# A change to a kernel

A Trainium2 kernel in raw Bass. Each change is traced through the code before it is run; then its result is given, and at the end why.

## The inputs

From the reference program:

~~~python
kernel_name = 'mk_dlrm_tower_d1_rec_r8_4e80d6'
~~~

The reference program's inputs, by name, type and shape:

~~~text
dense_ctx: float32 [512, 16]
ids: int32 [512, 39]
tbl_0: float32 [1000, 16]
tbl_1: float32 [125000, 16]
tbl_2: float32 [125000, 16]
tbl_3: float32 [1250, 16]
tbl_4: float32 [12500, 16]
tbl_5: float32 [12500, 16]
tbl_6: float32 [12500, 16]
tbl_7: float32 [1000, 16]
tbl_8: float32 [12500, 16]
tbl_9: float32 [1000, 16]
tbl_10: float32 [1000, 16]
tbl_11: float32 [12500, 16]
tbl_12: float32 [125000, 16]
tbl_13: float32 [1000, 16]
tbl_14: float32 [12500, 16]
tbl_15: float32 [1250, 16]
tbl_16: float32 [125000, 16]
tbl_17: float32 [1250, 16]
tbl_18: float32 [1000, 16]
tbl_19: float32 [1000, 16]
tbl_20: float32 [12500, 16]
tbl_21: float32 [1000, 16]
tbl_22: float32 [1250, 16]
tbl_23: float32 [1250, 16]
tbl_24: float32 [125000, 16]
tbl_25: float32 [1250, 16]
tbl_26: float32 [1000, 16]
tbl_27: float32 [12500, 16]
tbl_28: float32 [1250, 16]
tbl_29: float32 [1000, 16]
tbl_30: float32 [12500, 16]
tbl_31: float32 [1000, 16]
tbl_32: float32 [1250, 16]
tbl_33: float32 [12500, 16]
tbl_34: float32 [125000, 16]
tbl_35: float32 [125000, 16]
tbl_36: float32 [1250, 16]
tbl_37: float32 [1000, 16]
tbl_38: float32 [1250, 16]
W_top1: float32 [400, 512]
b_top1: float32 [512]
W_top2: float32 [512, 256]
b_top2: float32 [256]
W_top3: float32 [256, 1]
L0_rec_f0: float32 [1521, 128]
L0_rec_f1: float32 [4992, 128]
L0_rec_f2: float32 [4992, 128]
~~~

## The kernel

This version passes the check below. Parts that the changes do not touch are left out, as marked.

~~~python
from contextlib import ExitStack
import concourse.bass as bass
from concourse import mybir
F32 = mybir.dt.float32
F32R = mybir.dt.float32r
I32 = mybir.dt.int32
ALU = mybir.AluOpType
ACT = mybir.ActivationFunctionType
AX = mybir.AxisListType
B, F, D = 512, 39, 16
M = 128
BB = 32
NBLK = B // BB
COLS = BB * D
TILES = 4
TB = BB // TILES
SHIFTS = (F + 1) // 2
SPT = 3
L0T = -(-SHIFTS // SPT)
ROWS = SPT * F
FPC = 4
CH = -(-F // FPC)
GF = 4
NG = -(-F // GF)
FX = F + 1
# ... lines 26 to 30 left out
SLOTS = max(p.count("a") for p in PATTERN)
# ... lines 32 to 40 left out
SECOND_Z0_AT = {(2, 0): [0, 1], (2, 1): [2], (2, 2): [3, 4], (2, 3): [5, 6]}
FIRST_LOW_AT = {(0, 2): 1, (1, 0): 2, (1, 1): 3}
TFPC = 16
# ... lines 44 to 49 stand in the diff
HIGHS, LOWS = 4, 4
ZH_AT = {(0, 0): 3, (0, 4): 4, (1, 2): 5, (1, 3): 6}
ZH_EARLY_AT = {(2, 2): 0, (2, 5): 1, (3, 5): 2}
# ... lines 53 to 61 left out
PIECES = [(0, 2), (2, 4), (4, L0T)]
# ... lines 63 to 72 left out
assert W2_EARLY % W2_CHUNK == 0 and W2_RING * W2_CHUNK * M + L2_RING * B <= F * M
def on_pool(f):
    return f % 4 == 3
def turn(f, pool):
    return sum(on_pool(i) == pool for i in range(f + 1))
def rows_of(k):
# ... lines 79 to 89 stand in the diff
    H1T, H2T = wt1.shape[1] // 128, wt2.shape[1] // 128
    with ExitStack() as ctx:
        def sb(name, shape, dt=F32):
            return ctx.enter_context(nc.sbuf_tensor(name, shape, dt))
        def sem(name):
            return ctx.enter_context(nc.semaphore(name))
        w1h = sb("w1h", [128, F * M], F32R)
        w1l = sb("w1l", [128, F * M], F32R)
        w0s = sb("w0s", [128, L0T, M])
        wt1_sb = sb("wt1_sb", [128, 4, H1T * 128])
# ... lines 100 to 106 stand in the diff
        ids_sb = sb("ids_sb", [128, NBLK * CH + 2 * TGATHERS], I32)
        base_sb = ids_sb[:, (NBLK - 1) * CH:NBLK * CH]
        tile_ids = ids_sb[:, NBLK * CH:NBLK * CH + TGATHERS]
        tile_base = ids_sb[:, NBLK * CH + TGATHERS:NBLK * CH + 2 * TGATHERS]
        idx = sb("idx", [128, CH], I32)
        idx_tiles = sb("idx_tiles", [128, TGATHERS], I32)
        idx_first = sb("idx_first", [128, 2, CH], I32)
        emb = sb("emb", [128, CH, D])
        emb_tiles = sb("emb_tiles", [128, TGATHERS, D])
        emb_first = sb("emb_first", [128, 2, CH, D])
        x0t = sb("x0t", [128, COLS])
        pairs = sb("pairs", [128, L0T, COLS])
        z0h = sb("z0h", [128, HIGHS * COLS], F32R)
        z0l = sb("z0l", [128, LOWS * COLS], F32R)
        x1h = sb("x1h", [128, COLS], F32R)
        x1l = sb("x1l", [128, COLS], F32R)
        x0c = sb("x0c", [128, TILES, FX])
        parts = sb("parts", [128, 2, SLOTS, GF * M])
        cur1 = sb("cur1", [128, 2, M])
        x0d = sb("x0d", [128, 2, TB, FX])
        gram = sb("gram", [128, FX, B])
        s0 = sb("s0", [128, B])
        graw = gram[:, :, :].rearrange("p f b -> p (f b)")
        w1raw = graw[:, 0:F * M]
        w0braw = graw[:, F * M:F * M + L0T * M].rearrange("p (t m) -> p t m", m=M)
        w2early = pairs[:, :, :].rearrange("p t n -> p (t n)")
        w2late = parts[:, 0, 0:3, :].rearrange("p k n -> p (k n)")[:, 0:(F - W2_EARLY) * M]
# ... lines 134 to 141 stand in the diff
        def low_slot(i):
            return z0l[0:rows_of(i), COLS * (i % LOWS):COLS * (i % LOWS) + COLS]
        def lanes(w, j):
            at = 2 * M * (j // 2) + j % 2
            return w[:, at:at + 2 * M - 1:2]
        def w2_slot(w, i):
            at = M * W2_CHUNK * (i % W2_RING)
            return w[:, at:at + M * (W2_CHUNKS[i][1] - W2_CHUNKS[i][0])]
# ... lines 150 to 155 stand in the diff
            return w2late[:, M * (a - W2_EARLY):M * (b - W2_EARLY)]
        psd = [ctx.enter_context(nc.psum_tensor(f"psd{i}", [128, 512], F32)) for i in range(D_RING)]
        psa = [ctx.enter_context(nc.psum_tensor(f"psa{i}", [128, 512], F32)) for i in range(A_RING)]
# ... lines 159 to 166 stand in the diff
        w1l_ready = sem("w1l_ready")
        ones_ready = sem("ones_ready")
# ... lines 169 to 184 left out
        l0_steps = sem("l0_steps")
        tr_done = sem("tr_done")
        s0_summed = sem("s0_summed")
# ... lines 188 to 200 left out
        w2l_dve = sem("w2l_dve")
        gh_ready = sem("gh_ready")
# ... lines 203 to 209 stand in the diff
        h2_ready = sem("h2_ready")
        y_done = sem("y_done")
# ... lines 212 to 215 left out
        def _(sp):
            def rows_at(row, parts, n):
                return bass.AP(scr_rows.tensor, row * COLS, [[D, parts], [FPC * COLS, n], [1, D]])
            def rows_to_dram(b):
                if b in (1, 3):
                    src = emb_first[:, b // 2, :, :]
                    sp.wait_ge(gathered_first[b // 2], 16 * CH)
                else:
                    src = emb
                    sp.wait_ge(gathered, 16 * CH * (1 if b == 2 else b - 2))
                if b > 1:
                    for done, n in zip(loaded, PIECE_DMAS):
                        sp.wait_ge(done, 16 * n * (b - 1))
                sp.dma_start(rows_at(0, 128, CH - 1), src[:, 0:CH - 1, :]).then_inc(scr_written, 16)
                sp.dma_start(rows_at(FPC * (CH - 1), LAST, 1), src[0:LAST, CH - 1:CH, :]).then_inc(scr_written, 16)
                sp.dma_start(rows_at(F, 128, SHIFTS // FPC), src[:, 0:SHIFTS // FPC, :]).then_inc(scr_written, 16)
            def load_rows(b):
                sp.wait_ge(scr_written, 16 * SCR_DMAS * b)
                for i, (first, end) in enumerate(PIECES):
                    sp.wait_ge(l0_steps, L0T * (b - 1) + end)
                    for k in range(SPT):
                        n = min(end, len(range(k, SHIFTS, SPT))) - first
                        src = bass.AP(scr_rows.tensor, (k + SPT * first) * COLS, [[COLS, F], [SPT * COLS, n], [1, COLS]])
                        sp.dma_start(pairs[F * k:F * k + F, first:first + n, :], src).then_inc(loaded[i], 16)
                    if i == 0:
                        if b == 1:
                            sp.wait_ge(z0_first, 2 * TILES)
                            sp.wait_ge(tr_first, TILES)
                        else:
                            sp.wait_ge(z0_ready, L0T * (b - 1))
                            sp.wait_ge(tr_done, b - 1)
                        for k in range(SPT):
                            sp.dma_start(x0t[F * k:F * k + F, :], scr_rows[0:F, :]).then_inc(loaded[0], 16)
            def first_rows_to_dram(t):
                sp.wait_ge(gathered_tile[t], 16 * TCH)
                src = emb_tiles[:, TCH * t:TCH * t + TCH, :]
                row = [[D, 128], [TFPC * TB * D, TCH - 1], [1, D]]
                at = t * (F + SHIFTS) * TB * D
                sp.dma_start(bass.AP(scr_first.tensor, at, row), src[:, 0:TCH - 1, :]).then_inc(first_written[t], 16)
                last = TB * (F - TFPC * (TCH - 1))
                sp.dma_start(bass.AP(scr_first.tensor, at + TFPC * (TCH - 1) * TB * D, [[D, last], [1, D]]),
                             src[0:last, TCH - 1, :]).then_inc(first_written[t], 16)
                sp.dma_start(bass.AP(scr_first.tensor, at + F * TB * D, [[D, 128], [1, D]]),
                             src[:, 0, :]).then_inc(first_written[t], 16)
                rest = TB * (SHIFTS - TFPC)
                sp.dma_start(bass.AP(scr_first.tensor, at + (F + TFPC) * TB * D, [[D, rest], [1, D]]),
                             src[0:rest, 1, :]).then_inc(first_written[t], 16)
            def load_first_rows(t):
                sp.wait_ge(first_written[t], 16 * FIRST_WRITES)
                at = t * (F + SHIFTS) * TB * D
                c = slice(128 * t, 128 * t + 128)
                src = bass.AP(scr_first.tensor, at, [[0, SPT], [TB * D, F], [1, TB * D]])
                sp.dma_start(x0t[0:ROWS, c], src).then_inc(first_loaded[t], 16)
                for k in range(SPT):
                    n = len(range(k, SHIFTS, SPT))
                    src = bass.AP(scr_first.tensor, at + k * TB * D, [[TB * D, F], [SPT * TB * D, n], [1, TB * D]])
                    sp.dma_start(pairs[F * k:F * k + F, 0:n, c], src).then_inc(first_loaded[t], 16)
            sp.dma_start(ids_sb[:, :], ids).then_inc(ids_in, 16)
# ... lines 274 to 278 left out
            for b in range(1, NBLK):
                rows_to_dram(b)
# ... lines 281 to 291 stand in the diff
            sp.dma_start(wt2_sb, wt2.rearrange("(k p) n -> p k n", p=128)).then_inc(wt2_in, 16)
            sp.wait_ge(y_ready, 1)
            sp.dma_start(out.rearrange("b o -> o b"), y_sb[:, :]).then_inc(stored, 16)
            sp.wait_ge(stored, 16)
        @block.gpsimd
        def _(pool):
            def row_numbers(b, at):
                pool.wait_ge(scr_written, 16 * SCR_DMAS * (b - 1))
                pool.tensor_tensor(idx[:, :], ids_sb[:, at], base_sb, ALU.add).then_inc(idx_ready, 1)
            def gather_early(i, c):
                n = BB * min(FPC, F - FPC * c)
                pool.indirect_dma_start(emb_first[0:n, i, c, :], None, tables,
                                        bass.IndirectOffsetOnAxis(idx_first[0:n, i, c:c + 1], 0)
                                        ).then_inc(gathered_first[i], 16)
            def gather(c):
                n = BB * min(FPC, F - FPC * c)
                pool.indirect_dma_start(emb[0:n, c, :], None, tables,
                                        bass.IndirectOffsetOnAxis(idx[0:n, c:c + 1], 0)).then_inc(gathered, 16)
            def z0(b, k):
# ... lines 311 to 313 left out
                rows = F * len(range(SPT * k, min(SPT * k + SPT, SHIFTS)))
                pool.tensor_tensor(pairs[0:rows, k, :], x0t[0:rows, :], pairs[0:rows, k, :], ALU.mult).then_inc(z0_ready, 1)
            def pair_low_part(b, k):
                i = SPLIT.index(k)
                pool.wait_ge(z0h_ready, (b - 2) * NS + i + 1)
                if i >= LOWS:
                    pool.wait_ge(l0_steps, L0T * b + SPLIT[i - LOWS] + 1)
                elif not fresh(b):
                    pool.wait_ge(l0_steps, L0T * b)
                pool.tensor_tensor(low_slot(i), pairs[0:rows_of(k), k, :], high_slot(i).bitcast(F32),
                                   ALU.subtract).then_inc(z0l_ready, 1)
            def spread(b, t):
                T = b * TILES + t
                pool.wait_ge(x0c_ready, T + 1)
                if t >= 2 or not starts(b):
                    pool.wait_ge(g2_done, T - 1)
                pool.tensor_tensor(x0d[:, t % 2, :, :],
                                   x0c[:, t, :].unsqueeze(1).to_broadcast([128, TB, FX]),
                                   mask_sb[:, :].unsqueeze(2).to_broadcast([128, TB, FX]),
                                   ALU.mult).then_inc(x0d_ready, 1)
            def gather_tile(t, c):
                n = TB * min(TFPC, F - TFPC * c)
                i = TCH * t + c
                pool.indirect_dma_start(emb_tiles[0:n, i, :], None, tables,
# ... lines 338 to 360 left out
            def block_of(b, ahead, ahead2, gather_ahead, at=None):
# ... lines 362 to 365 left out
                if gather_ahead:
                    row_numbers(b + 3, at)
# ... lines 368 to 371 left out
                spread(b, 0)
# ... lines 373 to 383 left out
                spread(b, 1)
# ... lines 385 to 390 left out
                spread(b, 2)
# ... lines 392 to 403 left out
                spread(b, 3)
# ... lines 405 to 408 left out
                    pair_low_part(b + 2, 1)
                if gather_ahead:
# ... lines 411 to 416 stand in the diff
            pool.wait_ge(idx_ready, 1)
            for t in range(TILES):
# ... lines 419 to 422 left out
            pool.tensor_tensor(idx[:, :], ids_sb[:, CH:2 * CH], base_sb, ALU.add).then_inc(idx_ready, 1)
            pool.wait_ge(idx_ready, 4)
# ... lines 425 to 437 stand in the diff
            for f in range(F):
                if on_pool(f):
                    pool.wait_ge(gh_ready, f + 1)
                    if f >= L2_RING:
# ... lines 442 to 447 stand in the diff
                dve.wait_ge(first_loaded[t], 16 * FIRST_LOADS)
                c = slice(128 * t, 128 * t + 128)
                dve.tensor_tensor(pairs[0:ROWS, 0:L0T - 1, c], pairs[0:ROWS, 0:L0T - 1, c],
                                  x0t[0:ROWS, c].unsqueeze(1).to_broadcast([ROWS, L0T - 1, 128]), ALU.mult).then_inc(z0_first, 1)
                rows = rows_of(L0T - 1)
                dve.tensor_tensor(pairs[0:rows, L0T - 1, c], x0t[0:rows, c], pairs[0:rows, L0T - 1, c], ALU.mult).then_inc(z0_first, 1)
            def z0_of_second(k):
# ... lines 455 to 457 left out
                rows = rows_of(k)
                dve.tensor_tensor(pairs[0:rows, k, :], x0t[0:rows, :], pairs[0:rows, k, :], ALU.mult).then_inc(z0_ready, 1)
            def low_part(b, t):
                dve.wait_ge(x1h_ready, b * TILES + t + 1)
                c = slice(128 * t, 128 * t + 128)
                dve.tensor_tensor(x1l[:, c], ps0[:, c], x1h[:, c].bitcast(F32), ALU.subtract).then_inc(x1l_ready, 1)
            def sum_cur0(b, at):
                dve.wait_ge(l0_steps, L0T * (b + 1))
                dve.tensor_reduce(s0[:, at], ps0[:, :].rearrange("p (b d) -> p b d", d=D), AX.X,
                                  ALU.add).then_inc(s0_summed, 1)
            def sum_half(t, first, end):
                terms = parts[:, t % 2, :, :].rearrange("p k (j m i) -> p m (k j) i", m=M, i=2)
                return dve.tensor_reduce(cur1[:, t % 2, first:end], terms[:, first:end, :, :], AX.XY, ALU.add)
            def finish_first_half(b, t):
                T = b * TILES + t
                dve.wait_ge(act_prods, b * NA + A_OFF[t + 1])
                dve.wait_ge(acc_steps, b * ND + D_OFF[t + 1])
                if t >= 2 or not starts(b):
                    dve.wait_ge(g2_done, T - 1)
# ... lines 477 to 479 left out
            def block_of(b, ahead, at=None):
                for t in range(TILES):
                    T = b * TILES + t
                    groups = [g for g in range(NG) if PATTERN[t][g] == "d"]
                    for n, g in enumerate(groups):
                        d = D_OFF[t] + n
                        y = psd[d % D_RING]
                        if n == 0:
                            dve.wait_ge(x0c_ready, T + 1)
                        dve.wait_ge(act_prods, b * NA + A_OFF[t] + n + 1)
                        dve.wait_ge(y_d, b * ND + d + 1)
                        for j in range(min(GF, F - GF * g)):
                            acc = lanes(parts[:, t % 2, n, :], j)
                            op = dve.scalar_tensor_tensor(acc, y[:, M * j:M * j + M],
                                                          x0c[:, t, GF * g + j:GF * g + j + 1], acc,
                                                          ALU.mult, ALU.add)
                        op.then_inc(acc_steps, 1)
                        if (t, n) == (0, 0) and not starts(b):
                            low_part(b, TILES - 1)
                        if n == 0 and (t or not starts(b)):
                            finish_second_half((t - 1) % TILES)
                        if starts(b) and (t, n) in FIRST_LOW_AT:
                            low_part(b, FIRST_LOW_AT[t, n])
                            if FIRST_LOW_AT[t, n] == TILES - 1:
                                sum_cur0(0, slice(0, BB))
                        if starts(b) and (t, n) in FIRST_Z0_AT:
                            z0_of_first(FIRST_Z0_AT[t, n])
                        if starts(b):
                            for k in SECOND_Z0_AT.get((t, n), []):
                                z0_of_second(k)
                        if ahead:
                            if (t, n) == (SUM_AT_FIRST if starts(b) else SUM_AT):
                                sum_cur0(b + 1, at)
                            low_at = LOW_AT_FIRST if starts(b) else LOW_AT
                            if (t, n) in low_at:
                                low_part(b + 1, low_at[t, n])
                    finish_first_half(b, t)
            dve.memset(w0braw[0:F, 0, :], 0.0).then_inc(w0_summed, 1)
            dve.wait_ge(w0_summed, 1)
            dve.wait_ge(w0_in, 48)
            dve.tensor_tensor(w0s[0:ROWS, :, :], w0s[0:ROWS, :, :], w0braw[0:ROWS, :, :], ALU.add).then_inc(w0_summed, 1)
            def w1_low(k):
                c = slice(k * (F * M // 3), (k + 1) * (F * M // 3))
                dve.wait_ge(w1h_ready, k + 1)
                dve.tensor_tensor(w1l[:, c], w1raw[:, c], w1h[:, c].bitcast(F32), ALU.subtract).then_inc(w1l_ready, 1)
# ... lines 525 to 527 left out
            dve.tensor_tensor(w0l[0:ROWS, :], split_w0, w0h[0:ROWS, :].bitcast(F32), ALU.subtract).then_inc(w0l_ready, 1)
# ... lines 529 to 532 left out
            block_of(0, True, slice(BB, 2 * BB))
            low_part(1, 1)
            low_part(1, 2)
            with dve.Fori(1, NBLK - 2) as b:
                block_of(b, True, bass.ds((b + 1) * BB, BB))
            block_of(NBLK - 2, True, slice((NBLK - 1) * BB, NBLK * BB))
            block_of(NBLK - 1, False)
            finish_second_half(TILES - 1)
            for f in range(F):
                for i in range(1, len(W2_CHUNKS)):
                    if f == (W2_CHUNKS[i - 1][0] - W2_AHEAD if i > 1 else 0):
# ... lines 544 to 546 left out
                        dve.tensor_tensor(w2_slot(w1l, i), w2_part(*W2_CHUNKS[i]), w2_slot(w1h, i).bitcast(F32),
                                          ALU.subtract).then_inc(w2l_dve, 1)
                if not on_pool(f):
                    dve.wait_ge(gh_ready, f + 1)
                    if f >= L2_RING:
# ... lines 552 to 557 stand in the diff
                i = SPLIT.index(k)
                act.wait_ge(z0_ready, (b - 1) * L0T + k + 1)
                if i >= HIGHS:
                    act.wait_ge(l0_steps, L0T * b + SPLIT[i - HIGHS] + 1)
                elif not fresh(b):
                    act.wait_ge(l0_steps, L0T * b)
                act.activation(high_slot(i), pairs[0:rows_of(k), k, :], ACT.Copy).then_inc(z0h_ready, 1)
            def high_part(b, t):
                c = slice(128 * t, 128 * t + 128)
                if starts(b) and t < TILES - 1:
                    act.wait_ge(l0_first, t + 1)
                elif starts(b):
                    act.wait_ge(l0_steps, L0T)
                elif t == 0:
                    act.wait_ge(l0_steps, L0T * (b + 1))
                    act.wait_ge(s0_summed, b + 1)
                else:
                    act.wait_ge(x1l_ready, b * TILES + t)
# ... lines 576 to 581 stand in the diff
                else:
                    act.wait_ge(tr_done, b)
                    act.wait_ge(acc_steps, (b - 1) * ND + D_OFF[t + 1])
                    act.wait_ge(act_prods, (b - 1) * NA + A_OFF[t + 1])
                    act.wait_ge(x0d_ready, (b - 1) * TILES + t + 1)
                act.activation(x0c[:, t, 0:F], pst[:, ROWS * t:ROWS * t + F], ACT.Copy).then_inc(x0c_ready, 1)
            def gram_out(T, at):
                act.wait_ge(g2_done, T + 1)
                act.activation(gram[:, :, at], psg[:, 0:TB * FX].rearrange("p (b f) -> p f b", f=FX),
                               ACT.Copy).then_inc(g2_copied, 1)
            def block_of(b, ahead, ahead2):
                for t in range(TILES):
                    T = b * TILES + t
                    groups = [g for g in range(NG) if PATTERN[t][g] == "a"]
                    for n, g in enumerate(groups):
                        a = A_OFF[t] + n
                        y = psa[a % A_RING]
                        act.wait_ge(y_a, b * NA + a + 1)
                        if n == 0:
                            act.wait_ge(x0c_ready, T + 1)
                            if t >= 2 or not starts(b):
                                act.wait_ge(c1_ready, T - 1)
                        dst = parts[:, t % 2, n, :]
                        for j in range(GF):
                            op = act.activation(lanes(dst, j), y[:, M * j:M * j + M], ACT.Copy,
                                                scale=x0c[:, t, GF * g + j:GF * g + j + 1])
                        op.then_inc(act_prods, 1)
                        if n == 1 and (t >= 2 or not starts(b)):
                            at = (slice((T - 2) * TB, (T - 1) * TB) if isinstance(T, int)
                                  else bass.ds((T - 2) * TB, TB))
                            gram_out(T - 2, at)
                        if ahead and not starts(b) and (t, n) in ZH_AT:
                            pair_high_part(b + 1, ZH_AT[t, n])
                        if ahead2 and not starts(b) and (t, n) in ZH_EARLY_AT:
                            pair_high_part(b + 2, ZH_EARLY_AT[t, n])
                        if t == 0 and n == 0 and not starts(b):
# ... lines 618 to 623 stand in the diff
                        if ahead:
                            high_at = HIGH_AT_FIRST if starts(b) else HIGH_AT
                            if (t, n) in high_at:
                                high_part(b + 1, high_at[t, n])
                            scalars_at = SCALARS_AT_FIRST if starts(b) else SCALARS_AT
                            if (t, n) in scalars_at:
                                scalars(b + 1, scalars_at[t, n])
            act.dma_start(w0s[0:ROWS, :, :], w0a).then_inc(w0_in, 16)
            act.dma_start(w0braw[F:ROWS, 0, :], w0b[F:ROWS, 0, :]).then_inc(w0_in, 16)
            act.dma_start(w0braw[0:ROWS, 1:L0T, :], w0b[:, 1:L0T, :]).then_inc(w0_in, 16)
            third = F * M // 3
            w1v = w1.rearrange("(f g) m -> g f m", g=128)
            w1raw_v = w1raw.rearrange("g (f m) -> g f m", m=M)
            for k in range(2):
                act.dma_start(w1raw_v[:, 13 * k:13 * k + 13, :], w1v[:, 13 * k:13 * k + 13, :]).then_inc(w1_in[k], 16)
# ... lines 639 to 645 stand in the diff
                c = slice(k * third, (k + 1) * third)
                act.wait_ge(w1_in[k], 16)
                act.activation(w1h[:, c], w1raw[:, c], ACT.Copy).then_inc(w1h_ready, 1)
# ... lines 649 to 651 left out
            act.activation(w0h[0:ROWS, :], split_w0, ACT.Copy).then_inc(w0h_ready, 1)
# ... lines 653 to 656 left out
            block_of(0, True, True)
# ... lines 658 to 662 left out
            with act.Fori(1, NBLK - 2) as b:
                block_of(b, True, True)
            block_of(NBLK - 2, True, False)
            block_of(NBLK - 1, False, False)
            def w2_high(i):
                if i >= W2_RING:
                    act.wait_ge(l2_steps, W2_CHUNKS[i - W2_RING][1])
                if W2_CHUNKS[i][0] == W2_EARLY:
                    act.wait_ge(w2b_in, 16)
                act.activation(w2_slot(w1h, i), w2_part(*W2_CHUNKS[i]), ACT.Copy).then_inc(w2h_ready, 1)
            act.wait_ge(y_a, NBLK * NA)
            act.wait_ge(y_d, NBLK * ND)
            act.wait_ge(w2a_in, 16)
            w2_high(0)
            for T in range(NBLK * TILES - 2, NBLK * TILES):
                gram_out(T, slice(T * TB, (T + 1) * TB))
                if T == NBLK * TILES - 2:
                    w2_high(1)
            act.wait_ge(g2_copied, NBLK * TILES)
            for f in range(F):
                for i in range(2, len(W2_CHUNKS)):
                    if f == W2_CHUNKS[i - 1][0] - W2_AHEAD:
                        w2_high(i)
# ... lines 686 to 698 stand in the diff
            act.wait_ge(y_done, 1)
            act.activation(y_sb[:, :], psg[0:1, :], ACT.Copy).then_inc(y_ready, 1)
        @block.tensor
        def _(pe):
            def layer0(b, k):
                if k == 0:
                    pe.wait_ge(x1l_ready, b * TILES)
                    if isinstance(b, int) and b == 1:
                        pe.wait_ge(s0_summed, 1)
                pe.wait_ge(z0_ready, (b - 1) * L0T + k + 1)
                if k in SPLIT and in_halves(b):
# ... lines 710 to 712 left out
                    w = slice(M * i, M * i + M)
                    pe.matmul(ps0[:, :], w0h[0:rows_of(k), w], high_slot(i), start=(k == 0), stop=False)
                    pe.matmul(ps0[:, :], w0h[0:rows_of(k), w], low_slot(i), start=False, stop=False)
                    pe.matmul(ps0[:, :], w0l[0:rows_of(k), w], high_slot(i), start=False, stop=(k == L0_END)).then_inc(l0_steps, 1)
                    return
                rows = F * len(range(SPT * k, min(SPT * k + SPT, SHIFTS)))
                pe.matmul(ps0[:, :], w0s[0:rows, k, :], pairs[0:rows, k, :], start=(k == 0), stop=(k == L0_END)).then_inc(l0_steps, 1)
            def first_tile(t):
# ... lines 721 to 724 left out
                c = slice(128 * t, 128 * t + 128)
                pe.transpose(pst[:, ROWS * t:ROWS * t + ROWS], x0t[0:ROWS, c], ident_sb[0:ROWS, :]).then_inc(tr_first, 1)
                for k in range(L0T):
                    pe.wait_ge(z0_first, 2 * t + (2 if k == L0T - 1 else 1))
                    rows = rows_of(k)
                    op = pe.matmul(ps0[:, c], w0s[0:rows, k, :], pairs[0:rows, k, c], start=(k == 0), stop=(k == L0_END))
                    if t == TILES - 1:
                        op.then_inc(l0_steps, 1)
                    elif k == L0_END:
                        op.then_inc(l0_first, 1)
            def turn_x0(b):
                pe.wait_ge(loaded[0], 16 * PIECE_DMAS[0] * b)
                pe.wait_ge(x0c_ready, b * TILES)
                for t in range(TILES):
                    op = pe.transpose(pst[:, ROWS * t:ROWS * t + ROWS], x0t[0:ROWS, 128 * t:128 * t + 128], ident_sb[0:ROWS, :])
                op.then_inc(tr_done, 1)
            def grams(T, t):
                pe.wait_ge(c1_ready, T + 1)
                pe.wait_ge(x0d_ready, T + 1)
                if not isinstance(T, int) or T > 0:
                    pe.wait_ge(g2_copied, T)
                pe.matmul(psg[:, 0:TB * FX], cur1[:, t % 2, :], x0d[:, t % 2, :, :].rearrange("p b f -> p (b f)"),
                          start=True, stop=True).then_inc(g2_done, 1)
            def block_of(b, ahead):
                for t in range(TILES):
                    T = b * TILES + t
                    d, a = D_OFF[t], A_OFF[t]
                    hi, lo = x1h[:, 128 * t:128 * t + 128], x1l[:, 128 * t:128 * t + 128]
                    pe.wait_ge(x1h_ready, T + 1)
                    for g in range(NG):
                        n = M * min(GF, F - GF * g)
                        c = slice(GF * M * g, GF * M * g + n)
                        if PATTERN[t][g] == "d":
                            y, full = psd[d % D_RING], y_d
                            if d >= D_RING or not starts(b):
                                pe.wait_ge(acc_steps, b * ND + d - D_RING + 1)
                            d += 1
                        else:
                            y, full = psa[a % A_RING], y_a
                            if a >= A_RING or not starts(b):
                                pe.wait_ge(act_prods, b * NA + a - A_RING + 1)
                            a += 1
                        if starts(b) and t == 0:
                            third = -(-(c.start + n) // (F * M // 3))
                            pe.wait_ge(w1h_ready, third)
                            pe.wait_ge(w1l_ready, third)
                        pe.matmul(y[:, 0:n], hi, w1h[:, c], start=True, stop=False)
                        pe.matmul(y[:, 0:n], hi, w1l[:, c], start=False, stop=False)
                        if g == 0:
                            pe.wait_ge(x1l_ready, T + 1)
                        pe.matmul(y[:, 0:n], lo, w1h[:, c], start=False, stop=True).then_inc(full, 1)
                        if ahead:
                            l0_at = L0_AT_FIRST if starts(b) else L0_AT
                            for k in l0_at.get((t, g), []):
                                layer0(b + 1, k)
                            if (t, g) == (TURN_AT_FIRST if starts(b) else TURN_AT):
                                turn_x0(b + 1)
                        if starts(b) and (t, g) in FIRST_AT:
                            first_tile(FIRST_AT[t, g])
                        if g == NG - 1 and (t or not starts(b)):
                            grams(T - 1, (t - 1) % TILES)
# ... lines 786 to 789 left out
            pe.wait_ge(ident_in, 16)
            first_tile(0)
            block_of(0, True)
            pe.wait_ge(w0l_ready, 1)
            with pe.Fori(1, NBLK - 2) as b:
# ... lines 795 to 812 stand in the diff
                if f == W2_CHUNKS[i][0]:
                    pe.wait_ge(w2h_ready, i + 1)
# ... lines 815 to 818 left out
                m = slice(M * (f % W2_CHUNK), M * (f % W2_CHUNK) + M)
                w_high, w_low = w2_slot(w1h, i)[:, m], w2_slot(w1l, i)[:, m]
                pe.wait_ge(gh_ready, f + 1)
                pe.matmul(psg[:, :], w_high, gram_slot(w1h, f), start=(f == 0), stop=False)
                pe.matmul(psg[:, :], w_low, gram_slot(w1h, f), start=False, stop=False)
                if on_pool(f):
                    pe.wait_ge(gl_pool, turn(f, True))
                else:
# ... lines 827 to 839 stand in the diff
                for m in range(H2T):
                    op = pe.matmul(psd[m][:, :], wt2_sb[:, k, 128 * m:128 * m + 128], h1[:, k, :],
                                   start=(k == 0), stop=(k == H1T - 1))
                    if k == H1T - 1:
                        op.then_inc(h2_done, 1)
            for k in range(H2T):
                pe.wait_ge(h2_ready, k + 1)
                op = pe.matmul(psg[0:1, :], wt3_sb[:, k:k + 1], h2[:, k, :], start=(k == 0), stop=(k == H2T - 1))
            op.then_inc(y_done, 1)
def kernel(**inputs):
    import numpy as np
# ... lines 851 to 853 left out
    arr = {k: np.asarray(v) for k, v in inputs.items()}
    tabs = [arr[f"tbl_{f}"] for f in range(F)]
    start = np.concatenate([[0], np.cumsum([t.shape[0] for t in tabs])])[:F]
    ids = np.concatenate([arr["ids"], arr["ids"][:, 0:CH * FPC - F]], axis=1)
    ids = ids[BB:].reshape(NBLK - 1, BB, CH, FPC).transpose(3, 1, 0, 2).reshape(128, (NBLK - 1) * CH)
    first_row = np.zeros(CH * FPC, np.int32)
    first_row[:F] = start
    base = np.repeat(first_row.reshape(CH, FPC).T, BB, axis=0)
    tile_ids = np.concatenate([arr["ids"][:BB], arr["ids"][:BB, 0:TCH * TFPC - F]], axis=1)
    tile_ids = tile_ids.reshape(TILES, TB, TCH, TFPC).transpose(3, 1, 0, 2).reshape(128, TGATHERS)
    tile_row = np.zeros(TCH * TFPC, np.int32)
    tile_row[:F] = start
    tile_base = np.tile(np.repeat(tile_row.reshape(TCH, TFPC).T, TB, axis=0), (1, TILES))
    f_of = np.arange(SPT * L0T * F).reshape(SPT * L0T, F) % F
    g_of = (f_of + np.arange(SPT * L0T)[:, None]) % F
# ... lines 869 to 874 stand in the diff
        "ids_and_first_rows": np.ascontiguousarray(np.concatenate([ids, base, tile_ids, tile_base], axis=1).astype(np.int32)),
        "w0_pairs": by_tile(f_of * F + g_of),
        "w0_mirrored": by_tile(g_of * F + f_of),
# ... lines 878 to 888 stand in the diff
    args = [nc.dram_tensor(k, v.shape, mybir.dt.from_np(v.dtype), kind="ExternalInput").ap() for k, v in arrays.items()]
    out = nc.dram_tensor("out_0", (B, 1), F32, kind="ExternalOutput").ap()
    build(nc, *args, out)
    result = run_bass_kernel_spmd(nc, [arrays], core_ids=[0])
    return result.results[0]["out_0"]
~~~

## The check

Each version is built for the chip and then run in the instruction-level simulator with its race detector on. The run must end, and the outputs must be finite and agree with the reference within bounds. A version can fail by a data race, a semaphore race, a deadlock, NaN or inf, wrong values, a read of memory that it has not written, or a refusal by the build. The simulator fills memory that was never written with NaN and refuses most reads of bytes that still belong to an earlier tile. The race detector takes semaphore waits and drains, with what follows from them, as order. Queue order serves between TensorE's matmuls and transposes, except in the row-tile case below; on another engine it does not order a compute instruction's write after an earlier compute instruction's read, whatever the distance. It also counts as data races, when nothing orders them, two engines on one PSUM bank and 32-partition quadrant, reads included; two matmuls from different row tiles of one tiling mode into one bank and quadrant; and two Pool instructions in which different Q7 cores both read or both write the same 16 partitions, the cores being counted from each operand's start partition. A wait on an engine's compute instruction covers its earlier compute instructions. Most reads of SBUF or PSUM bytes last written under another tensor's name are refused, padding included.

## Change 1, to the kernel above

~~~diff
--- before.py
+++ after.py
@@ -44,6 +44,9 @@
 TCH = -(-F // TFPC)
 TGATHERS = TILES * TCH
 WARMING = 4
+DENSE_ROWS, DENSE_END = 17, 81
+TOP_HIGH_AT = {(0, 2): 0, (0, 4): 3, (1, 2): 1, (1, 4): 2}
+TOP_IN_HIGH_AT = {(2, 2): 0, (2, 4): 1}
 SPLIT = list(range(L0T))
 L0_END = 6
 NS = len(SPLIT)
@@ -79,11 +82,13 @@
     return F * len(range(SPT * k, min(SPT * k + SPT, SHIFTS)))
 def starts(b):
     return isinstance(b, int) and b == 0
+def ends(b):
+    return isinstance(b, int) and b == NBLK - 1
 def fresh(b):
     return isinstance(b, int) and b == 2
 def in_halves(b):
     return not isinstance(b, int) or b >= 2
-def build(nc, tables, ids, w0a, w0b, w1, w2, wt1, bt1, wt2, bt2, wt3, dense, mask, ident, out):
+def build(nc, tables, ids, w0a, w0b, w1, w2, wt1, wt2, bt2, wt3, dense, wt1d, mask, ident, out):
     scratch = nc.dram_tensor("x0_rows", (F + SHIFTS, BB, D), F32, kind="Internal").ap()
     scr_rows = scratch.rearrange("f b d -> f (b d)")
     scr_first = nc.dram_tensor("x0_rows_first", (TILES, F + SHIFTS, TB * D), F32, kind="Internal").ap()
@@ -100,7 +105,6 @@
         w0h = sb("w0h", [128, NS * M], F32R)
         w0l = sb("w0l", [128, NS * M], F32R)
         wt3_sb = sb("wt3_sb", [128, H2T])
-        bt1_sb = sb("bt1_sb", [128, H1T])
         bt2_sb = sb("bt2_sb", [128, H2T])
         mask_sb = sb("mask_sb", [128, TB])
         ident_sb = sb("ident_sb", [128, ROWS])
@@ -134,8 +138,10 @@
         h1 = parts[:, 1, 2:2 + H1T, :]
         h2 = parts[:, 0, 3:3 + H2T, :]
         wt2_sb = parts[:, 1, 0:H1T * H2T * 128 // B, :].rearrange("p a n -> p (a n)").rearrange("p (k n) -> p k n", k=H1T)
-        dense_sb = x0t[0:16, :]
-        s2 = parts[:, 0, 3 + H2T, :]
+        dense_sb = x0t[0:DENSE_END, :]
+        dense_h = w0h[0:DENSE_END, 0:B]
+        s0h, s0l = w0l[:, 0:B], z0l[:, 3 * H1T * 128:3 * H1T * 128 + B]
+        s1h, s1l = x1h[:, :], x1l[:, :]
         y_sb = s0[0:1, :]
         def high_slot(i):
             return z0h[0:rows_of(i), COLS * (i % HIGHS):COLS * (i % HIGHS) + COLS]
@@ -150,6 +156,12 @@
         def gram_slot(w, f):
             at = M * W2_CHUNK * W2_RING + B * (f % L2_RING)
             return w[:, at:at + B]
+        def top_high(part, m):
+            at = H1T * 128 * part + 128 * m
+            return z0h[:, at:at + 128] if part < 3 else z0h[0:DENSE_END, at:at + 128]
+        def top_low(part, m):
+            at = H1T * 128 * part + 128 * m
+            return z0l[:, at:at + 128]
         def w2_part(a, b):
             if b <= W2_EARLY:
                 return w2early[:, M * a:M * b]
@@ -159,8 +171,8 @@
         ps0 = ctx.enter_context(nc.psum_tensor("ps0", [128, 512], F32))
         pst = ctx.enter_context(nc.psum_tensor("pst", [128, 512], F32))
         psg = ctx.enter_context(nc.psum_tensor("psg", [128, 512], F32))
-        ids_in, w0_in, ident_in, const_in, mlp_in, wt2_in, w2a_in, w2b_in = (
-            sem(n) for n in ("ids_in", "w0_in", "ident_in", "const_in", "mlp_in", "wt2_in", "w2a_in", "w2b_in"))
+        ids_in, dense_in, w0_in, ident_in, const_in, mlp_in, wt2_in, w2a_in, w2b_in = (
+            sem(n) for n in ("ids_in", "dense_in", "w0_in", "ident_in", "const_in", "mlp_in", "wt2_in", "w2a_in", "w2b_in"))
         w1_in = [sem(f"w1_in{i}") for i in range(3)]
         w0_summed = sem("w0_summed")
         w1h_ready = sem("w1h_ready")
@@ -203,7 +215,14 @@
         gl_pool = sem("gl_pool")
         gl_dve = sem("gl_dve")
         l2_steps = sem("l2_steps")
-        s2_ready = sem("s2_ready")
+        s2h_ready = sem("s2h_ready")
+        s2l_ready = sem("s2l_ready")
+        wt1h_ready = sem("wt1h_ready")
+        wt1l_ready = sem("wt1l_ready")
+        top_in_high = sem("top_in_high")
+        top_in_low = sem("top_in_low")
+        s1h_ready = sem("s1h_ready")
+        s1l_ready = sem("s1l_ready")
         h1_done = sem("h1_done")
         h1_ready = sem("h1_ready")
         h2_done = sem("h2_done")
@@ -281,11 +300,11 @@
                 load_rows(b)
             w2v = w2.rearrange("(f g) m -> g f m", g=128)
             sp.dma_start(wt1_sb[:, 0:3, :], wt1[0:384, :].rearrange("(k p) n -> p k n", p=128)).then_inc(mlp_in, 16)
-            sp.dma_start(wt1_sb[0:16, 3, :], wt1[384:400, :]).then_inc(mlp_in, 16)
+            sp.dma_start(wt1_sb[0:DENSE_END, 3, :], wt1d).then_inc(mlp_in, 16)
             sp.wait_ge(l0_steps, L0T * NBLK)
             sp.dma_start(w2early.rearrange("g (f m) -> g f m", m=M), w2v[:, 0:W2_EARLY, :]).then_inc(w2a_in, 16)
             sp.wait_ge(tr_done, NBLK - 1)
-            sp.dma_start(dense_sb, dense).then_inc(mlp_in, 16)
+            sp.dma_start(dense_sb, dense).then_inc(dense_in, 16)
             sp.wait_ge(c1_ready, NBLK * TILES - 1)
             sp.dma_start(w2late.rearrange("g (f m) -> g f m", m=M), w2v[:, W2_EARLY:F, :]).then_inc(w2b_in, 16)
             sp.wait_ge(c1_ready, NBLK * TILES)
@@ -411,6 +430,15 @@
                     gather(9)
                 if ahead2:
                     pair_low_part(b + 2, 2)
+            def top_low_part(part):
+                pool.wait_ge(wt1h_ready, [1, 3, 4][part])
+                n = H1T * 128
+                c = slice(n * part, n * part + n)
+                pool.tensor_tensor(z0l[:, c], wt1_sb[:, part, :], z0h[:, c].bitcast(F32), ALU.subtract).then_inc(wt1l_ready, 1)
+            def mixed_top_low_part():
+                pool.wait_ge(wt1h_ready, 2)
+                mixed = z0h[64:DENSE_END, 3 * H1T * 128:4 * H1T * 128]
+                pool.tensor_tensor(mixed, wt1_sb[64:DENSE_END, 3, :], mixed.bitcast(F32), ALU.subtract).then_inc(wt1l_ready, 1)
             pool.memset(x0c[:, :, F:FX], 1.0).then_inc(ones_ready, 1)
             pool.wait_ge(ids_in, 16)
             pool.tensor_tensor(idx_tiles[:, :], tile_ids, tile_base, ALU.add).then_inc(idx_ready, 1)
@@ -425,13 +453,29 @@
             for c in range(CH):
                 gather_early(0, c)
             pool.wait_ge(ones_ready, 1)
-            pool.wait_ge(const_in, 16 * 4)
+            pool.wait_ge(const_in, 16 * 3)
             first_block()
             with pool.Fori(1, NBLK - 3) as b:
                 block_of(b, True, True, True, bass.ds((b + 2) * CH, CH))
             block_of(NBLK - 3, True, True, False)
             block_of(NBLK - 2, True, False, False)
-            block_of(NBLK - 1, False, False, False)
+            spread(NBLK - 1, 0)
+            top_low_part(0)
+            pool.wait_ge(wt1l_ready, 1)
+            mixed_top_low_part()
+            pool.wait_ge(wt1l_ready, 2)
+            spread(NBLK - 1, 1)
+            top_low_part(1)
+            top_low_part(2)
+            spread(NBLK - 1, 2)
+            pool.wait_ge(top_in_high, 1)
+            pool.tensor_tensor(s0l, s0[:, :], s0h.bitcast(F32), ALU.subtract).then_inc(top_in_low, 1)
+            pool.wait_ge(top_in_high, 2)
+            pool.wait_ge(top_in_low, 1)
+            low = w0h[32:64, 0:B]
+            pool.tensor_tensor(low, x0t[32:64, :], low.bitcast(F32), ALU.subtract).then_inc(top_in_low, 1)
+            pool.wait_ge(top_in_low, 2)
+            spread(NBLK - 1, 3)
             pool.wait_ge(w2h_ready, 1)
             pool.tensor_tensor(w2_slot(w1l, 0), w2_part(*W2_CHUNKS[0]), w2_slot(w1h, 0).bitcast(F32),
                                ALU.subtract).then_inc(w2l_pool, 1)
@@ -442,6 +486,9 @@
                         pool.wait_ge(l2_steps, f - L2_RING + 1)
                     pool.tensor_tensor(gram_slot(w1l, f), gram[:, f, :], gram_slot(w1h, f).bitcast(F32),
                                        ALU.subtract).then_inc(gl_pool, 1)
+                if f == F // 2:
+                    pool.wait_ge(s1h_ready, 1)
+                    pool.tensor_tensor(s1l, gram[:, F, :], s1h.bitcast(F32), ALU.subtract).then_inc(s1l_ready, 1)
         @block.vector
         def _(dve):
             def z0_of_first(t):
@@ -552,6 +599,8 @@
                         dve.wait_ge(l2_steps, f - L2_RING + 1)
                     dve.tensor_tensor(gram_slot(w1l, f), gram[:, f, :], gram_slot(w1h, f).bitcast(F32),
                                       ALU.subtract).then_inc(gl_dve, 1)
+            dve.wait_ge(s2h_ready, 1)
+            dve.tensor_tensor(gram_slot(w1l, 0), psg[:, :], gram_slot(w1h, 0).bitcast(F32), ALU.subtract).then_inc(s2l_ready, 1)
         @block.scalar
         def _(act):
             def pair_high_part(b, k):
@@ -576,6 +625,18 @@
                 if not starts(b):
                     act.wait_ge(y_d, (b - 1) * ND + D_OFF[t + 1])
                 act.activation(x1h[:, c], ps0[:, c], ACT.Copy).then_inc(x1h_ready, 1)
+            def top_high_part(part):
+                act.wait_ge(mlp_in, 16 * 2)
+                act.wait_ge(l0_steps, L0T * NBLK)
+                n, rows = H1T * 128, 128 if part < 3 else DENSE_END
+                act.activation(z0h[0:rows, n * part:n * part + n], wt1_sb[0:rows, part, :], ACT.Copy).then_inc(wt1h_ready, 1)
+            def top_in_high_part(i):
+                if i == 0:
+                    act.wait_ge(s0_summed, NBLK)
+                    act.activation(s0h, s0[:, :], ACT.Copy).then_inc(top_in_high, 1)
+                else:
+                    act.wait_ge(dense_in, 16)
+                    act.activation(dense_h, dense_sb, ACT.Copy).then_inc(top_in_high, 1)
             def scalars(b, t):
                 if starts(b):
                     act.wait_ge(tr_first, t + 1)
@@ -618,6 +679,10 @@
                             high_part(b, 3)
                         if t == 0 and n == 1 and not starts(b):
                             scalars(b, 3)
+                        if ends(b) and (t, n) in TOP_HIGH_AT:
+                            top_high_part(TOP_HIGH_AT[t, n])
+                        if ends(b) and (t, n) in TOP_IN_HIGH_AT:
+                            top_in_high_part(TOP_IN_HIGH_AT[t, n])
                         if starts(b) and (t, n) in FIRST_HIGH_AT:
                             scalars(b, FIRST_HIGH_AT[t, n])
                             high_part(b, FIRST_HIGH_AT[t, n])
@@ -639,7 +704,6 @@
             act.dma_start(ident_sb[0:ROWS, :], ident).then_inc(ident_in, 16)
             act.dma_start(mask_sb[:, :], mask).then_inc(const_in, 16)
             act.dma_start(w1raw_v[:, 26:F, :], w1v[:, 26:F, :]).then_inc(w1_in[2], 16)
-            act.dma_start(bt1_sb[:, :], bt1).then_inc(const_in, 16)
             act.dma_start(bt2_sb[:, :], bt2).then_inc(const_in, 16)
             act.dma_start(wt3_sb[:, :], wt3).then_inc(const_in, 16)
             def w1_high(k):
@@ -686,13 +750,15 @@
                 if f >= L2_RING:
                     act.wait_ge(l2_steps, f - L2_RING + 1)
                 act.activation(gram_slot(w1h, f), gram[:, f, :], ACT.Copy).then_inc(gh_ready, 1)
+                if f == F // 2:
+                    act.activation(s1h, gram[:, F, :], ACT.Copy).then_inc(s1h_ready, 1)
             act.wait_ge(l2_steps, F)
-            act.activation(s2[:, :], psg[:, :], ACT.Copy).then_inc(s2_ready, 1)
-            act.wait_ge(const_in, 16 * 4)
+            act.activation(gram_slot(w1h, 0), psg[:, :], ACT.Copy).then_inc(s2h_ready, 1)
+            act.wait_ge(const_in, 16 * 3)
             act.wait_ge(c1_ready, NBLK * TILES)
             for m, y in enumerate([ps0, pst, psa[0], psa[1]][:H1T]):
                 act.wait_ge(h1_done, m + 1)
-                act.activation(h1[:, m, :], y[:, :], ACT.Relu, bias=bt1_sb[:, m:m + 1]).then_inc(h1_ready, 1)
+                act.activation(h1[:, m, :], y[:, :], ACT.Relu).then_inc(h1_ready, 1)
             for m in range(H2T):
                 act.wait_ge(h2_done, m + 1)
                 act.activation(h2[:, m, :], psd[m][:, :], ACT.Relu, bias=bt2_sb[:, m:m + 1]).then_inc(h2_ready, 1)
@@ -795,18 +861,18 @@
                 block_of(b, True)
             block_of(NBLK - 2, True)
             block_of(NBLK - 1, False)
-            pe.wait_ge(mlp_in, 16 * 3)
-            pe.wait_ge(const_in, 16 * 4)
-            pe.wait_ge(s0_summed, NBLK)
+            pe.wait_ge(wt1l_ready, 4)
+            pe.wait_ge(top_in_low, 2)
             pe.wait_ge(x0c_ready, NBLK * TILES)
             banks = [ps0, pst, psa[0], psa[1]][:H1T]
             for m, y in enumerate(banks):
-                c = slice(128 * m, 128 * m + 128)
                 if m == 2:
                     grams(NBLK * TILES - 1, TILES - 1)
                     pe.wait_ge(act_prods, NBLK * NA)
-                pe.matmul(y[:, :], wt1_sb[:, 0, c], s0[:, :], start=True, stop=False)
-                pe.matmul(y[:, :], wt1_sb[0:16, 3, c], dense_sb, start=False, stop=False)
+                pe.matmul(y[:, :], top_high(0, m), s0h, start=True, stop=False)
+                pe.matmul(y[:, :], top_low(0, m), s0h, start=False, stop=False)
+                pe.matmul(y[:, :], top_high(0, m), s0l, start=False, stop=False)
+                pe.matmul(y[:, :], top_high(3, m), dense_h, start=False, stop=False)
             pe.wait_ge(g2_copied, NBLK * TILES)
             for f in range(F):
                 i = f // W2_CHUNK
@@ -827,13 +893,20 @@
                     pe.wait_ge(gl_dve, turn(f, False))
                 op = pe.matmul(psg[:, :], w_high, gram_slot(w1l, f), start=False, stop=(f == F - 1))
                 op.then_inc(l2_steps, 1)
+            pe.wait_ge(s1l_ready, 1)
             for m, y in enumerate(banks):
-                c = slice(128 * m, 128 * m + 128)
-                pe.matmul(y[:, :], wt1_sb[:, 1, c], gram[:, F, :], start=False, stop=False)
-            pe.wait_ge(s2_ready, 1)
+                pe.matmul(y[:, :], top_high(1, m), s1h, start=False, stop=False)
+                pe.matmul(y[:, :], top_low(1, m), s1h, start=False, stop=False)
+                pe.matmul(y[:, :], top_high(1, m), s1l, start=False, stop=False)
+            pe.wait_ge(s2h_ready, 1)
             for m, y in enumerate(banks):
-                c = slice(128 * m, 128 * m + 128)
-                pe.matmul(y[:, :], wt1_sb[:, 2, c], s2[:, :], start=False, stop=True).then_inc(h1_done, 1)
+                pe.matmul(y[:, :], top_high(2, m), gram_slot(w1h, 0), start=False, stop=False)
+                pe.matmul(y[:, :], top_low(2, m), gram_slot(w1h, 0), start=False, stop=False)
+                if m == 1:
+                    pe.wait_ge(s2l_ready, 1)
+                    pe.matmul(banks[0][:, :], top_high(2, 0), gram_slot(w1l, 0), start=False, stop=True).then_inc(h1_done, 1)
+                if m >= 1:
+                    pe.matmul(y[:, :], top_high(2, m), gram_slot(w1l, 0), start=False, stop=True).then_inc(h1_done, 1)
             pe.wait_ge(wt2_in, 16)
             for k in range(H1T):
                 pe.wait_ge(h1_ready, k + 1)
@@ -869,6 +942,11 @@
     w0 = arr["L0_rec_f0"]
     def by_tile(rows):
         return np.ascontiguousarray(w0[rows.reshape(-1)].reshape(L0T, ROWS, M).transpose(1, 0, 2))
+    def thrice(rows):
+        out = np.zeros((DENSE_END, rows.shape[1]), np.float32)
+        for at in (0, 32, 64):
+            out[at:at + DENSE_ROWS] = rows
+        return out
     samples = np.arange(128)[:, None] // D == np.arange(TB)[None, :]
     arrays = {
         "tables": np.concatenate(tabs, axis=0),
@@ -878,11 +956,11 @@
         "w1": arr["L0_rec_f1"],
         "w2": arr["L0_rec_f2"],
         "w_top1": arr["W_top1"],
-        "b_top1": np.ascontiguousarray(arr["b_top1"].reshape(-1, 128).T),
         "w_top2": arr["W_top2"],
         "b_top2": np.ascontiguousarray(arr["b_top2"].reshape(-1, 128).T),
         "w_top3": np.ascontiguousarray(arr["W_top3"].reshape(-1, 128).T),
-        "dense": np.ascontiguousarray(arr["dense_ctx"].T),
+        "dense_and_one": thrice(np.concatenate([arr["dense_ctx"].T, np.ones((1, B), np.float32)])),
+        "w_top1_dense_and_bias": thrice(np.concatenate([arr["W_top1"][384:400], arr["b_top1"].reshape(1, -1)])),
         "sample_mask": samples.astype(np.float32),
         "identity": np.eye(ROWS, dtype=np.float32),
     }
~~~

### Trace

1. The diff in order, without judgement.
 - New constants; `ends(b)`; the `build` signature drops `bt1` and adds `wt1d`.
 - `bt1_sb` is removed. `dense_sb` becomes `x0t[0:81]`. Aliases are added: `dense_h` on w0h, `s0h` on w0l, `s0l` on z0l, `s1h`/`s1l` on x1h/x1l. `s2` goes; `top_high`/`top_low` view z0h/z0l.
 - Semaphores: `dense_in`, `s2h/s2l_ready`, `wt1h/wt1l_ready`, `top_in_high/low`, `s1h/s1l_ready`.
 - SP: wt1d goes to `wt1_sb[0:81,3]`; dense uses `dense_in`.
 - Pool: the last block is written out with top-layer low parts; s1l is added at f=19.
 - DVE: s2l. ACT: high parts in the last block, s1h, s2h; the bias is removed.
 - PE: top layer 1 becomes three f32r products per part, with new waits.
 - Host: `thrice`; new arrays.

2. Argument order. The dict gives tables, ids, two w0, w1, w2, w_top1, w_top2, b_top2, w_top3, dense_and_one, w_top1_dense_and_bias, mask, identity. The signature has wt1, wt2, bt2, wt3, dense, wt1d, mask, ident, so they match. `thrice` gives 81 rows, 17 at each of 0, 32 and 64, which equals DENSE_END.

3. Sizes. `banks` has at most four entries, so take H1T=4. z0h and z0l hold 4*512=2048 columns. `top_high(3,3)` ends at 1536+384+128=2048, and `s0l` covers 1536:2048. w0h/w0l have 7*128=896 columns, at least 512. `top_low` is used only for parts 0..2, columns 0:1536, so it never meets s0l.

4. Are the mixed dense operands arithmetically right? Weight rows 0:17 and 32:49 are high, and rows 64:81 become low through `mixed_top_low_part`. Dense rows 0:17 and 64:81 are high; rows 32:64 become low. The product is high·high + high·low + low·high. Gap rows are zero on both sides, from `np.zeros` through the DMA and Copy. The ones row times b_top1 supplies the bias. The values hold; only low·low is dropped, as in the other parts.

5. ACT's overwrite of z0h. `top_high_part` waits `l0_steps` 7*16=112 and `mlp_in` 32, which is exactly the two DMAs left on that semaphore. layer0(15) matmuls are the last PE readers. Pool's pair_low reads precede them through z0l_ready (that PE wait lies in lines left out; the matmul using low_slot depends on it). w0h and w0l have the same last readers, and their ACT writes at tile 2 follow that wait.

6. Increment order. ACT runs part 0 at (0,2), part 3 at (0,4), part 1 at (1,2), part 2 at (1,4), so wt1h_ready is 1, 2, 3, 4 in that order. Pool waits 1 for part 0, 2 for mixed, 3 and 4 for parts 1 and 2. wt1l_ready reaches 4, which PE awaits. Does (1,4) exist? PATTERN is left out; (1,3), (0,4) and (2,5) appear in passing tables, but five ACT groups in tile 1 is not shown. No printed line contradicts it.

7. Deadlock around the spreads. spread(15,0) has T=60 and needs g2_done 59, which is grams(58) at the end of block 14. Pool then waits for ACT (0,2) and (0,4) in tile 60. PE needs grams(59) there, with x0d_ready 60 from block 14. spread(15,1) needs g2_done 60. Parts 1 and 2 need ACT up to (1,4); PE at the end of tile 61 needs x0d_ready 61, already given. spread(15,2) follows. Pool waits for ACT (2,4) in tile 62; PE at that tile's end needs x0d_ready 62, given by spread(15,1). spread(15,3) then needs g2_done 62, from the end of tile 62. grams(62) needs x0d_ready 63, and the final grams(63) needs 64. The chain moves.

8. `dense_in`: SP waits l0_steps 112 and tr_done 15, both met in block 14, with no c1 wait before it. x0t readers are the transposes (tr_done) and the z0 multiplies (z0_ready, then l0). The DMA write is ordered, and ACT at (2,4) cannot starve.

9. Pool cores. `mixed_top_low_part` starts at partition 64, so core 0 takes 64..79, which core 4 takes in a start-0 instruction. The Trainium skill's GPSIMD reference says consecutive Pool instructions are no barrier between cores. `pool.wait_ge(wt1l_ready, 1)` stands before and `wt1l_ready, 2` after; the first also covers spread(15,0). The x0t[32:64] instruction is bracketed by `top_in_low` 1 and 2. Both mismatched instructions are fenced on both sides.

10. s0. ACT waits s0_summed 16, writes s0h, and Pool writes s0l after top_in_high 1. PE's removed s0_summed wait is recovered through top_in_low 2. ps0's other readers: x1l_ready 64 was awaited by PE in tile 63. The late y_sb write over s0 follows y_done, which follows top_in_low, so both earlier s0 readers are covered, ACT's own included. z0l columns 1536:2048 were last read before l0_steps 112.

11. Banks. ps0 and pst are opened after x0c_ready 64; psa[0] and psa[1] after act_prods at m==2. Each has one start and one final stop. Do K=81 and K=128 use different row tiles? 81 rows exceed 64, so both span the full array. All operands are F32R and written as F32R, the Pool subtractions included.

12. s1. After f=19, ACT copies gram[:,F] into x1h; y_a and y_d totals were awaited, so PE is finished with x1h/x1l. DVE's reads of x1h precede PE through x1l_ready. Pool (19%4==3) waits s1h_ready, and ACT needs only l2_steps 19-L2_RING+1 for that iteration. Pool writes x1l, and PE waits s1l_ready 1. No cycle appears.

13. s2. ACT waits l2_steps 39, then writes gram_slot(w1h,0); its old reader DVE precedes PE by the `gl_dve` waits. DVE waits s2h_ready before reading psg, so two engines never share that bank at once. Its w1l slot 0 has no pending PE reader. PE waits s2l_ready at m==1, finishes bank 0, then bank 1, then 2 and 3: h1_done follows the order ACT expects. The final psg write follows both reads.

14. const_in has three DMAs, and waits are 48. PE's removed wait for wt3_sb is covered by ACT's wait before h1/h2. wt1_sb is now read by ACT and Pool only, after mlp_in 32.

15. Weighing. No printed line gives a fault. The riskiest access is the in-place Pool write of z0h partitions 64:81, closed by wt1h_ready 2 and the wt1l_ready waits on either side. The remaining doubt is the unseen PATTERN count for (1,4) and builder rules. The forecast is that the version passes.

Verdict before the run: it passes the check (chance of passing: 85 in 100).

### Result

The version passed the check.

## Why change 1 passed

A near version failed with a data race:

~~~text
RaceCondition: Serialization hazard (Pool instruction with Q7 core 4 reading SBUF partitions 64-79 then Pool instruction with Q7 core 0 reading SBUF partitions 64-79): the earlier instruction is Pool instruction #442 and engine Pool is only synchronized with Pool instructions through #440 when the current instruction issues; two Q7 cores both reading, or both writing, the same 16 SBUF partitions at the same time can corrupt data and hang the Pool engine (seen on trn2 hardware). Make the Pool engine wait for the earlier instruction's completion before it issues the current one.
Earlier instruction:
[cut]
~~~

From that version to this one:

~~~diff
--- before.py
+++ after.py
@@ -462,5 +462,7 @@
             spread(NBLK - 1, 0)
             top_low_part(0)
+            pool.wait_ge(wt1l_ready, 1)
             mixed_top_low_part()
+            pool.wait_ge(wt1l_ready, 2)
             spread(NBLK - 1, 1)
             top_low_part(1)
@@ -470,6 +472,8 @@
             pool.tensor_tensor(s0l, s0[:, :], s0h.bitcast(F32), ALU.subtract).then_inc(top_in_low, 1)
             pool.wait_ge(top_in_high, 2)
+            pool.wait_ge(top_in_low, 1)
             low = w0h[32:64, 0:B]
             pool.tensor_tensor(low, x0t[32:64, :], low.bitcast(F32), ALU.subtract).then_inc(top_in_low, 1)
+            pool.wait_ge(top_in_low, 2)
             spread(NBLK - 1, 3)
             pool.wait_ge(w2h_ready, 1)
~~~

The place where this could most easily break is the Pool instruction on partitions 64 to 80, `mixed_top_low_part`. Its operands start at partition 64, so Q7 core 0 serves 64-79, while in a start-0 instruction such as `top_low_part(0)` or `spread` core 4 serves them. The rule comes from the message: two Q7 cores must not both read, or both write, the same 16 partitions unless Pool waits for the earlier instruction. The Trainium skill's GPSIMD reference supplies the ground, that consecutive Pool instructions are no barrier between cores.

`pool.wait_ge(wt1l_ready, 1)` makes Pool wait for `top_low_part(0)`, and with it `spread(NBLK - 1, 0)`; `pool.wait_ge(wt1l_ready, 2)` holds `spread(NBLK - 1, 1)` until the mixed instruction ends. The pair on `top_in_low` does the same around the write of `w0h[32:64, 0:B]`, where core 0 serves 32-47.

The near version lacks these four waits. Its message has core 4 reading 64-79, then core 0, with Pool synchronised only through #440 when the earlier one is #442. That order, start 0 then start 64, fits `top_low_part(0)` followed by `mixed_top_low_part()`, so the first added wait is likely the one missed. The faults the other three waits prevent were not run.

On a chip. No chip run of this version is shown, and a pass in the simulator leaves that open.

The trace in hindsight. The forecast was right. Step 9 decided it: it counts cores from the operand start and finds both offset instructions fenced on both sides.

Step 11 is sound: "81 rows exceed 64, so both span the full array" holds, and "Each has one start and one final stop" speaks of the top layer's groups, where each bank has one `start=True` and one `stop=True`. 

Steps 5 and 6 lean on left-out lines: the PE wait on `z0l_ready` and the entries of `PATTERN`. The pass settles that (1, 4) is reached, since PE waits for `wt1l_ready` 4 and the run ended, and that the builder accepts the operands.

To carry over. When a Pool instruction on operands starting at partition 32 or 64 is placed among start-0 Pool instructions, count the Q7 cores from each start and check for a completion wait both before and after it.
